# A change to a kernel

A Trainium2 kernel in raw Bass. Each change is traced through the code before it is run; then its result is given, and at the end why.

## The inputs

The reference program's inputs, by name, type and shape:

~~~text
x: float32 [12500, 256]
src: int32 [200000]
dst: int32 [200000]
L0_gnn_W_pre: float32 [256, 256]
L0_gnn_b_pre: float32 [256]
L0_gnn_W1: float32 [256, 256]
L0_gnn_b1: float32 [256]
L0_gnn_W2: float32 [256, 256]
L0_gnn_b2: float32 [256]
L0_gnn_W_post: float32 [256, 256]
L0_gnn_b_post: float32 [256]
L1_gnn_weight: float32 [256, 256]
L1_gnn_attn_l: float32 [4, 64]
L1_gnn_attn_r: float32 [4, 64]
~~~

## The kernel

This version passes the check below. Parts that the changes do not touch are left out, as marked.

~~~python
import concourse.bass as bass
from concourse import mybir
from contextlib import ExitStack
F32 = mybir.dt.float32
BF16 = mybir.dt.bfloat16
I32 = mybir.dt.int32
ALU = mybir.AluOpType
ACT = mybir.ActivationFunctionType
AX = mybir.AxisListType
P = 128
CPG = 4
WIN = 48
HALF = 2
GPI = 2 * HALF
CPH = CPG * HALF
CPI = 2 * CPH
RING = 4
LAG = 2
FB = 7
EPS = 1e-5
SLOPE = 0.01
def ceil(a, b):
    return -(-a // b)
def build_gnn(nc, x, src, dst, W_pre, b_pre, W1, b1, W2, b2, W_post, b_post, weight, attn_l,
              attn_r, out):
    N, D = x.shape
    E = src.shape[0]
    HEADS, DH = attn_l.shape
    KH = D // P
    TILES = ceil(N, P)
    LAST = N - (TILES - 1) * P
    NP = TILES * P
    ITERS = ceil(E, CPI * P)
    CHUNKS = ITERS * CPI
    GROUPS = ITERS * GPI
    FULL = E // P
    REST = E % P
    RAW = ceil(CHUNKS, P)
    XW = D + HEADS
    BATCHES = TILES // FB
    assert TILES % (2 * FB) == 0 and ITERS == TILES and KH == 2 and HEADS * DH == D
    assert RAW * P >= CHUNKS and GROUPS <= 512 and ITERS % 2 == 0 and LAG == 2
    tab1 = nc.dram_tensor("tab1", (NP, D), F32).ap()
    tab2 = nc.dram_tensor("tab2", (NP, D), F32).ap()
    xtab = nc.dram_tensor("xtab", (NP, XW), F32).ap()
    ltab = nc.dram_tensor("ltab", (NP, HEADS), F32).ap()
    dscr = nc.dram_tensor("dscr", (TILES, P), F32).ap()
    dst_row = dst.rearrange("(a e) -> a e", a=1)
    with ExitStack() as ctx:
        def sb(name, shape, dt=F32):
            return ctx.enter_context(nc.sbuf_tensor(name, shape, dt))
        def sem(name):
            return ctx.enter_context(nc.semaphore(name))
        acc = sb("acc", [P, KH, NP])
        accf = acc[:, :, :].rearrange("p h n -> p (h n)")
        idx = sb("idx", [P, CHUNKS + CPI], I32)
        fdst = sb("fdst", [P, TILES], I32)
        rel = sb("rel", [P, CHUNKS + CPI])
        base_i = sb("base_i", [1, GROUPS], I32)
        base_bc = sb("base_bc", [P, GROUPS])
        iota = sb("iota", [P, P])
        ident = sb("ident", [P, P])
        ones = sb("ones", [P, P])
        ones_b = sb("ones_b", [P, P], BF16)
        dinv = sb("dinv", [P, TILES + 1])
        G = sb("G", [P, RING * CPH, D])
        sel = sb("sel", [P, RING * CPH, WIN])
        selb = sel[:, 0:CPI // 2, :].bitcast(BF16).rearrange("p (j) w -> p (j w)")\
            .rearrange("p (j w) -> p j w", w=WIN)
        stage = sb("stage", [P, RING * CPH], I32)
        Wc = sb("Wc", [P, KH, D])
        W2s = sb("W2s", [P, KH, D])
        Wp = sb("Wp", [P, KH, D])
        Wx = sb("Wx", [P, KH, D + 2 * HEADS])
        bc_bc = sb("bc_bc", [P, D])
        bp_bc = sb("bp_bc", [P, D])
        b1c = sb("b1c", [P, KH])
        b2c = sb("b2c", [P, KH])
        xin = sb("xin", [P, 2, FB, D])
        h = sb("h", [P, 2, D])
        hT = sb("hT", [P, 2, KH, P])
        tsb = sb("tsb", [P, 2, D])
        tab = sb("tab", [P, 2, FB, D])
        diag = sb("diag", [P, P])
        tmp = sb("tmp", [P, KH, P])
        z = sb("z", [P, KH, P])
        xo = sb("xo", [P, D + 2 * HEADS])
        stats = sb("stats", [P, FB, KH, 6])
        mv = sb("mv", [P, 2, FB, 2])
        rs = sb("rs", [P, 2, 4, FB])
        drs = accf[:, 0:3 * TILES].rearrange("p (a t) -> p a t", a=3)
        degr = accf[0:TILES, 4 * TILES:4 * TILES + P]
        nrm = sb("nrm", [P, 2, 2, FB])
# ... lines 94 to 96 left out
        ob = Gf[:, 2 * FB * XW:2 * FB * (XW + D)].rearrange("p (q f w) -> p q f w", q=2, f=FB)
        wt = tab[:, 0, :, :]
        att = tab[:, 1, :, 0:DH]
        lg = sb("lg", [P, 2, FB, HEADS])
        fst = sb("fst", [P, 2, 2, FB], I32)
        sm = sb("sm", [P, 6, FB, HEADS])
        sr = sb("sr", [P, 3, FB])
        RW = RAW * P
# ... lines 105 to 123 left out
        agg = [ctx.enter_context(nc.psum_tensor(f"agg{i}", [P, 512], F32)) for i in range(2)]
        pD = ctx.enter_context(nc.psum_tensor("pD", [P, 512], F32))
        pA = [ctx.enter_context(nc.psum_tensor(f"pA{i}", [P, 512], F32)) for i in range(2)]
        pT = [ctx.enter_context(nc.psum_tensor(f"pT{i}", [P, 512], F32)) for i in range(2)]
        pX = ctx.enter_context(nc.psum_tensor("pX", [P, 512], F32))
# ... lines 129 to 143 left out
        s_wcc = sem("s_wcc")
        d_sel = [sem("d_sel0"), sem("d_sel1")]
        d_agg = sem("d_agg")
        d_add = sem("d_add")
        s_dout = sem("s_dout")
        s_din = sem("s_din")
        s_degT = sem("s_degT")
        s_deg = sem("s_deg")
        s_degc = sem("s_degc")
        s_droot = sem("s_droot")
        s_gate = sem("s_gate")
        s_dve = sem("s_dve")
        p_x = [sem("p_x0"), sem("p_x1")]
        p_var = sem("p_var")
        p_sd = sem("p_sd")
        p_ln = sem("p_ln")
        p_h = sem("p_h")
        p_hT = sem("p_hT")
        p_hTc = sem("p_hTc")
# ... lines 163 to 165 left out
        p_tT = sem("p_tT")
        p_acc = sem("p_acc")
        p_w = [sem("p_w0"), sem("p_w1")]
        p_dve = sem("p_dve")
        g_idx = [sem(f"g_idx{s}") for s in range(RING)]
        g_in = [sem(f"g_in{s}") for s in range(RING)]
        g_sel = [sem(f"g_sel{s}") for s in range(RING)]
        g_agg = sem("g_agg")
        g_add = sem("g_add")
        c_diag = sem("c_diag")
        c_dbc = sem("c_dbc")
        c_tmp = sem("c_tmp")
        c_z = sem("c_z")
        c_a = sem("c_a")
        c1_tab = sem("c1_tab")
        c1_tT = sem("c1_tT")
        c1_acc = sem("c1_acc")
        c1_w = sem("c1_w")
        c2_x = sem("c2_x")
        c2_x1 = sem("c2_x1")
# ... lines 186 to 211 left out
        def hold(eng, name, signal, value):
            eng.wait_ge(signal, value)
            eng.sem_inc(s_passed[name], 1)
        def cols(t):
            return bass.ds(t * P, P)
        def staged(c, s):
            return c * (ITERS // 2 + (s < 2)) + 1
        def iterations(eng, body):
            for r in range(2):
                body(r, r, False)
            with eng.Fori(1, ITERS // 2) as u:
                for r in range(2):
                    body(u * 2 + r, r, True, u)
        @block.sync
        def _(sp):
# ... lines 227 to 238 left out
            for o, i in ((wpre, W_pre), (w1s, W1), (W2s[:, :, :], W2), (Wp[:, :, :], W_post),
                         (Wx[:, :, 0:D], weight)):
                sp.dma_start(o, i.rearrange(kpd, p=P)).then_inc(s_wload, 16)
            sp.dma_start(bp_bc[:, :], b_post.rearrange("(a d) -> a d", a=1).to_broadcast([P, D])).then_inc(s_wload, 16)
            for a, w in enumerate((attn_r, attn_l)):
                sp.dma_start(attn[:, a, :], w.rearrange("(a h) d -> a (h d)", a=1).to_broadcast([P, D])).then_inc(s_wload, 16)
            with nc.allow_non_contiguous_dma(reason="three bias columns of 256 values"):
                for o, i in ((b1c[:, :], b1), (b2c[:, :], b2), (bpre_c, b_pre)):
                    sp.dma_start(o, i.rearrange("(k p) -> p k", p=P)).then_inc(s_bload, 16)
            def load_batch(n, b, tiles):
                sp.dma_start(xin[:, b, 0:tiles, :],
                             x[bass.ds(n * (FB * P), tiles * P), :].rearrange("(t p) d -> p t d", p=P))\
                  .then_inc(p_x[b], 16)
            def store_batch(n, b):
                sp.dma_start(tab1[bass.ds(n * (FB * P), FB * P), :].rearrange("(t p) d -> p t d", p=P),
                             tab[:, b, :, :]).then_inc(p_w[b], 16)
            load_batch(0, 0, FB)
            load_batch(1, 1, FB)
            sp.wait_ge(s_deg, 1)
            sp.dma_start(dscr.rearrange("t p -> (t p)").unsqueeze(0), deg[0:1, :]).then_inc(s_dout, 16)
            sp.wait_ge(s_dout, 16)
            sp.dma_start(degr, dscr).then_inc(s_din, 16)
            def sequence(i, loads):
                for b in range(2):
                    sp.wait_ge(p_h, i * (2 * FB) + FB * (b + 1))
                    if loads[b]:
                        load_batch(i * 2 + 2 + b, b, loads[b])
                    sp.wait_ge(p_tab, i * (2 * FB) + FB * (b + 1))
                    store_batch(i * 2 + b, b)
            SEQS = BATCHES // 2
            with sp.Fori(0, SEQS - 2) as i:
                sequence(i, (FB, FB))
            sequence(SEQS - 2, (FB, FB - 1))
            sp.dma_start(xin[0:LAST, 1, FB - 1, :], x[(TILES - 1) * P:N, :]).then_inc(p_x[1], 16)
            sequence(SEQS - 1, (0, 0))
            with sp.Fori(0, TILES) as t:
                sp.wait_ge(c1_tab, t + 1)
                sp.dma_start(tab2[cols(t), :], tab[:, 0, 0, :]).then_inc(c1_w, 16)
            sp.dma_start(xin[:, 0, 0, :], x[0:P, :]).then_inc(c2_x, 16)
            def store_x(t):
                sp.wait_ge(c2_xo, t + 1)
                sp.dma_start(xtab[cols(t), :], xo[:, 0:XW]).then_inc(c2_w, 16)
                sp.dma_start(ltab[cols(t), :], xo[:, XW:XW + HEADS]).then_inc(c2_w, 16)
            with sp.Fori(0, TILES - 2) as t:
                sp.wait_ge(c2_x1, t + 1)
                sp.dma_start(xin[:, 0, 0, :], x[cols(t + 1), :]).then_inc(c2_x, 16)
                store_x(t)
            t = TILES - 2
            sp.wait_ge(c2_x1, t + 1)
            sp.dma_start(xin[0:LAST, 0, 0, :], x[(t + 1) * P:N, :]).then_inc(c2_x, 16)
            store_x(t)
            store_x(t + 1)
            def store_out(b, q, tiles):
                sp.dma_start(out[bass.ds(b * FB * P, tiles * P), :].rearrange("(t p) d -> p t d", p=P),
                             ob[:, q, 0:tiles, :]).then_inc(f_out[q], 16)
            with sp.Fori(0, BATCHES // 2 - 1) as j:
                for q in range(2):
                    sp.wait_ge(f_ob, 2 * j + q + 1)
# ... lines 297 to 305 left out
        def _(pool):
            pool.memset(ones[:, :], 1.0)
            pool.memset(ones_b[:, :], 1.0)
            pool.memset(ident[:, :], 0.0).then_inc(s_const, 1)
            pool.iota(iota[:, :], [[1, P]], base=0, channel_multiplier=0,
                      allow_small_or_imprecise_dtypes=True).then_inc(s_const, 1)
            pool.wait_ge(s_const, 2)
            pool.affine_select(out=ident[:, :], in_=ident[:, :], compare_op=ALU.not_equal, fill=1.0,
                               base=0, pattern=[[-1, P]], channel_multiplier=1).then_inc(s_const, 1)
            pool.iota(gchk[:, 1, :].rearrange("p (i g) -> p i g", g=GPI), [[P, ITERS], [0, GPI]],
                      base=(1 - LAG) * P, channel_multiplier=0,
                      allow_small_or_imprecise_dtypes=True).then_inc(s_gate, 1)
            def gather(to, table, index):
                return pool.indirect_dma_start(out=to, out_offset=None, in_=table,
                                               in_offset=bass.IndirectOffsetOnAxis(ap=index, axis=0))
            pool.wait_ge(s_flag, 1)
# ... lines 322 to 324 left out
            with pool.If(bad == 0):
                for c, table in enumerate((tab1, tab2)):
                    if c:
                        pool.wait_ge(c1_w, 16 * TILES + 16)
                    with pool.Fori(0, ITERS // 2) as u:
                        for s in range(RING):
# ... lines 331 to 333 left out
            with pool.Else():
                for c, table in enumerate((tab1, tab2)):
                    if c:
                        pool.wait_ge(c1_w, 16 * TILES + 16)
                    with pool.Fori(0, FULL + (REST > 0)) as k:
                        hold(pool, "pool", w_idx, k + (c * (FULL + (REST > 0)) + 1))
# ... lines 340 to 348 left out
        def _(act):
            def relu_ln(o, i, b, m):
                return act.activation(o, i, ACT.Relu, bias=nrm[:, b, 1, m:m + 1], scale=nrm[:, b, 0, m:m + 1])
            def root(b, n, var, sd, at):
                act.wait_ge(var, at)
                act.activation(rs[:, b, 1, 0:n], rs[:, b, 0, 0:n], ACT.Sqrt).then_inc(sd, 1)
            root(0, FB, p_var, p_sd, 1)
            act.wait_ge(s_degc, 1)
            act.activation(drs[:, 1, :], drs[:, 0, :], ACT.Sqrt).then_inc(s_droot, 1)
            def sequence(i, first, last):
                done = i * (2 * FB)
                for m in range(2 * FB + 2):
                    if m == 5:
                        root(1, FB, p_var, p_sd, i * 2 + 2)
                    if m < 2 * FB:
                        if m % FB == 0:
                            act.wait_ge(p_ln, i * 2 + m // FB + 1)
                        relu_ln(h[:, m % 2, :], xin[:, m // FB, m % FB, :], m // FB, m % FB).then_inc(p_h, 1)
                    if 1 <= m <= 2 * FB:
                        act.wait_ge(p_hT, done + m)
                        act.copy(hT[:, (m - 1) % 2, :, :].rearrange("p k n -> p (k n)"),
                                 pT[(m - 1) % 2][:, 0:D]).then_inc(p_hTc, 1)
                    if m >= 2:
                        n = m - 2
                        if n % FB == 0 and not first:
                            act.wait_ge(p_w[n // FB], 16 * i)
                        act.wait_ge(p_t, done + n + 1)
                        act.activation(tab[:, n // FB, n % FB, :], tsb[:, n % 2, :], ACT.Copy,
                                       scale=dinv[:, bass.ds(i * (2 * FB) + n, 1)]).then_inc(p_tab, 1)
                    if m == 2 * FB - 1 and not last:
                        root(0, FB, p_var, p_sd, i * 2 + 3)
            sequence(0, True, False)
            with act.Fori(1, BATCHES // 2 - 1) as i:
                sequence(i, False, False)
            sequence(BATCHES // 2 - 1, False, True)
            for b in range(2):
                act.wait_ge(p_w[b], 16 * (BATCHES // 2))
            act.sem_inc(c1_w, 16)
            act.sem_inc(c2_w, 32)
            act.wait_ge(s_bload, 48)
            act.wait_ge(s_flag, 1)
            def tile_relu(c, t):
                T = t + c * TILES
                b = b2c if c else b1c
                act.wait_ge(c_tmp, T + 1)
                act.activation(z[:, 0, :], tmp[:, 0, :], ACT.Relu, bias=b[:, 0:1])
                act.activation(z[:, 1, :], tmp[:, 1, :], ACT.Relu, bias=b[:, 1:2]).then_inc(c_z, 1)
            def tile_rest(c, t):
                T = t + c * TILES
                if c == 0:
                    act.wait_ge(c1_w, t * 16 + 16)
                    act.wait_ge(c_a, T + 1)
                    act.activation(tab[:, 0, 0, :], pA[0][:, 0:D], ACT.Copy,
                                   scale=dinv[:, bass.ds(t, 1)]).then_inc(c1_tab, 1)
                    act.wait_ge(c1_tT, t + 1)
                    act.copy(acc[:, :, cols(t)], pT[0][:, 0:D].rearrange("p (k n) -> p k n", k=KH))\
                       .then_inc(c1_acc, 1)
                else:
                    root(0, 1, c2_var, c2_sd, t + 1)
                    act.wait_ge(c2_ln, t + 1)
                    relu_ln(h[:, 0, :].rearrange("p (k n) -> p k n", k=KH), acc[:, :, cols(t)], 0, 0)\
                        .then_inc(c2_h, 1)
                    act.wait_ge(c2_hT, t + 1)
                    act.copy(hT[:, 0, :, :].rearrange("p k n -> p (k n)"), pT[0][:, 0:D]).then_inc(c2_hTc, 1)
                    act.wait_ge(c2_w, t * 32 + 32)
                    act.wait_ge(c2_px, t + 1)
                    act.copy(xo[:, :], pX[:, 0:D + 2 * HEADS]).then_inc(c2_xo, 1)
            bad = act.value_load(flag_i[0:1, 0:1], min_val=0, max_val=1)
            with act.If(bad == 0):
                for c in range(2):
                    def put(i, r):
                        for q in range(2):
                            n = 2 * r + q
                            act.copy(stage[:, CPH * n:CPH * (n + 1)],
                                     idx[:, bass.ds(i * CPI + q * CPH, CPH)]).then_inc(g_idx[n], 1)
                    def iteration(i, r, consuming, u=0):
                        if consuming:
                            tile_relu(c, i - LAG)
                        if consuming or c or r:
                            act.wait_ge(g_agg, i * GPI + c * GROUPS)
                        put(i + 1, 1 - r)
                        if consuming:
                            tile_rest(c, i - LAG)
# ... lines 432 to 438 left out
            with act.Else():
                for c in range(2):
                    C = FULL + (REST > 0)
                    act.copy(stage[:, 0:1], idx[:, 0:1]).then_inc(w_idx, 1)
                    with act.Fori(1, C) as k:
                        act.wait_ge(w_done, k + c * C)
                        act.copy(stage[:, 0:1], idx[:, bass.ds(k, 1)]).then_inc(w_idx, 1)
                    with act.Fori(0, TILES) as t:
                        tile_relu(c, t)
                        tile_rest(c, t)
            def put_f(b, q):
                act.copy(fst[:, q, 0, :], fdst[:, bass.ds(b * FB, FB)])
                act.copy(fst[:, q, 1, :], idx[:, bass.ds(b * FB, FB)]).then_inc(f_idx[q], 1)
            put_f(0, 0)
            put_f(1, 1)
            def exps(j, q):
                act.wait_ge(f_sh, 2 * j + q + 1)
                act.activation(sm[:, 3, :, :], sm[:, 2, :, :], ACT.Exp).then_inc(f_e, 1)
# ... lines 457 to 464 left out
        def _(pe):
            def transposes(to, of, last):
                for k in range(KH):
                    ins = pe.transpose(to[:, k * P:(k + 1) * P], of(k), ident[:, :])
                ins.then_inc(last, 1)
            def dense(to, lhsT, w, last):
                n = w.shape[-1]
                for k in range(KH):
                    ins = pe.matmul(to[:, 0:n], lhsT(k), w[:, k, :], start=(k == 0), stop=(k == KH - 1))
                ins.then_inc(last, 1)
# ... lines 475 to 490 left out
            pe.wait_ge(s_viol, 1)
            pe.matmul(pX[0:1, 0:1], fsum[:, 4:5], ones[:, 0:1], start=True, stop=True).then_inc(s_vsum, 1)
            pe.wait_ge(s_wload, 16 * 8)
            for k in range(KH):
                for m in range(KH):
                    ins = pe.transpose(pT[k][:, m * P:(m + 1) * P], wpre[:, m, k * P:(k + 1) * P], ident[:, :])
            ins.then_inc(s_wT, 1)
            pe.wait_ge(s_wTc, 1)
# ... lines 499 to 503 left out
            for k in range(KH):
                ins = pe.matmul(pD[:, 0:D], bpre_c[:, k:k + 1].to_broadcast([P, P]), w1s[:, k, :],
                                start=(k == 0), stop=(k == KH - 1))
            ins.then_inc(s_wc, 1)
            pe.wait_ge(s_flag, 1)
            bad = pe.value_load(flag_i[0:1, 0:1], min_val=0, max_val=1)
            with pe.If(bad == 0):
                with pe.Fori(0, ITERS) as i:
                    for g in range(GPI):
                        if g % HALF == 0:
                            pe.wait_ge(d_sel[g // HALF], i + 1)
                        pe.wait_ge(d_add, i * GPI + (g + 1))
                        for j in range(CPG):
                            ins = pe.matmul(agg[g % 2][:, 0:WIN], ones_b[:, :], selb[:, g * CPG + j, :],
                                            start=(j == 0), stop=(j == CPG - 1))
                        ins.then_inc(d_agg, 1)
            pe.wait_ge(s_din, 16)
            pe.transpose(pX[:, 0:TILES], degr, ident[0:TILES, 0:TILES]).then_inc(s_degT, 1)
            def sequence(i):
                done = i * (2 * FB)
                for m in range(2 * FB + 2):
                    if m < 2 * FB:
                        pe.wait_ge(p_h, done + m + 1)
                        transposes(pT[m % 2], lambda k: h[:, m % 2, k * P:(k + 1) * P], p_hT)
                    if 1 <= m <= 2 * FB:
                        q = (m - 1) % 2
                        pe.wait_ge(p_hTc, done + m)
                        dense(pA[q], lambda k: hT[:, q, k, :], Wc[:, :, :], p_a)
                    if m >= 2:
                        n = m - 2
                        pe.wait_ge(p_tab, done + n + 1)
                        transposes(agg[n % 2], lambda k: tab[:, n // FB, n % FB, k * P:(k + 1) * P], p_tT)
            pe.wait_ge(s_wcc, 1)
            with pe.Fori(0, BATCHES // 2) as i:
                sequence(i)
            pe.wait_ge(p_acc, TILES)
            def spread(c, t):
                pe.wait_ge(c_diag, t + (c * (TILES + 1) + 1))
                pe.matmul(pD[:, 0:P], ones[:, :], diag[:, :], start=True, stop=True).then_inc(c_dbc, 1)
            def project(c, t):
                pe.wait_ge(c_z, t + (c * TILES + 1))
                dense(pA[0], lambda k: z[:, k, :], (Wp if c else W2s)[:, :, :], c_a)
            def turn(c, t):
                if c == 0:
                    pe.wait_ge(c1_tab, t + 1)
                    transposes(pT[0], lambda k: tab[:, 0, 0, k * P:(k + 1) * P], c1_tT)
                else:
                    pe.wait_ge(c2_h, t + 1)
                    transposes(pT[0], lambda k: h[:, 0, k * P:(k + 1) * P], c2_hT)
            def attention(c, t):
                if c:
                    pe.wait_ge(c2_hTc, t + 1)
                    dense(pX, lambda k: hT[:, 0, k, :], Wx[:, :, :], c2_px)
            def consume(c, t):
                for step in (spread, project, turn, attention):
                    step(c, t)
            def group(c, i, r, g, u):
                s = 2 * r + g // HALF
                if g % HALF == 0:
                    pe.wait_ge(g_sel[s], u + staged(c, s))
                    pe.wait_ge(g_in[s], u * (16 * CPH) + (c * (ITERS // 2) + 1) * 16 * CPH)
                pe.wait_ge(g_add, i * GPI + (c * GROUPS + g + 1))
                first = 2 * r * CPH + g * CPG
                for k in range(KH):
                    for j in range(first, first + CPG):
                        ins = pe.matmul(agg[g % 2][:, k * WIN:(k + 1) * WIN],
                                        G[:, j, k * P:(k + 1) * P], sel[:, j, :],
                                        start=(j == first), stop=(j == first + CPG - 1))
                ins.then_inc(g_agg, 1)
            with pe.If(bad == 0):
                for c in range(2):
                    order = ({0: spread, 1: project, 2: turn}, {0: spread, 1: project, 3: turn, 4: attention})[c]
                    def iteration(i, r, consuming, u=0):
                        for g in range(GPI + 1):
                            if consuming and g in order:
                                order[g](c, i - LAG)
                            if g < GPI:
                                group(c, i, r, g, u)
                    iterations(pe, iteration)
                    with pe.Fori(TILES - LAG, TILES) as t:
                        consume(c, t)
            with pe.Else():
                for c in range(2):
                    C = FULL + (REST > 0)
                    with pe.Fori(0, C) as k:
                        pe.wait_ge(w_in, k * 16 + (c * C + 1) * 16)
                        transposes(pT[0], lambda m: G[:, 0, m * P:(m + 1) * P], w_T)
                    with pe.Fori(0, TILES) as t:
                        consume(c, t)
        @block.vector
        def _(dve):
            class Chain:
                def __init__(self, sem, at=0):
                    self.sem, self.at = sem, at
                def __call__(self, ins, more=0, apart=False):
                    self.at += 1
                    ins.then_inc(self.sem, 1)
                    if apart:
                        hold(dve, "dve", self.sem, self.at + more)
                    else:
                        dve.wait_ge(self.sem, self.at + more)
            link = Chain(s_dve)
            dve.memset(raw_s, 0)
            dve.memset(raw_d, 0).then_inc(s_pad, 1)
# ... lines 608 to 640 left out
            dve.wait_ge(s_vsum, 1)
            dve.tensor_scalar(flag_i[0:1, 0:1], pX[0:1, 0:1], 0.0, None, ALU.is_gt).then_inc(s_flag, 1)
            link(dve.memset(rel[:, FULL + (REST > 0):], -1.0))
            if REST:
# ... lines 645 to 667 left out
            bad = dve.value_load(flag_i[0:1, 0:1], min_val=0, max_val=1)
            def polish(to, r, v, t, step):
                step(dve.tensor_tensor(t, r, r, ALU.mult))
                step(dve.tensor_tensor(t, t, v, ALU.mult))
                step(dve.tensor_scalar(t, t, -0.5, 1.5, ALU.mult, ALU.add))
                step(dve.tensor_tensor(to, r, t, ALU.mult))
            def variance(b, n, var):
                dve.tensor_scalar(rs[:, b, 0, 0:n], mv[:, b, 0:n, 1], EPS, None, ALU.add).then_inc(var, 1)
            def rstd(b, n, sd, at, link, last):
                dve.wait_ge(sd, at)
                link(dve.reciprocal(rs[:, b, 2, 0:n], rs[:, b, 1, 0:n]))
                polish(nrm[:, b, 0, 0:n], rs[:, b, 2, 0:n], rs[:, b, 0, 0:n], rs[:, b, 3, 0:n], link)
                dve.scalar_tensor_tensor(out=nrm[:, b, 1, 0:n], in0=mv[:, b, 0:n, 0], scalar=-1.0,
                                         in1=nrm[:, b, 0, 0:n], op0=ALU.mult, op1=ALU.mult).then_inc(last, 1)
            def moments(b, tiles, of, chain, more):
                for m in tiles:
                    for k in range(KH):
                        ins = dve.bn_stats(stats[:, m, k, :], of(m, k))
                chain(ins, more, apart=True)
                for m in tiles:
                    ins = dve.bn_aggr(mv[:, b, m, :], stats[:, m, :, :])
                return ins
            def of_batch(b):
                return lambda m, k: xin[:, b, m, k * P:(k + 1) * P]
            PAIRS = [range(m, min(m + 2, FB)) for m in range(0, FB, 2)]
# ... lines 693 to 700 left out
            def select(to, i, s, q, last):
                dve.tensor_tensor(to[:, s * CPH:(s + 1) * CPH, :],
                                  rel[:, bass.ds(i * CPI + q * CPH, CPH)].unsqueeze(2).to_broadcast([P, CPH, WIN]),
                                  iota[:, 0:WIN].unsqueeze(1).to_broadcast([P, CPH, WIN]),
                                  ALU.is_equal).then_inc(last, 1)
            def windows(g, n):
                _, values = nc.values_load_multi_w_load_instructions(
                    base_i[0:1, bass.ds(g, n)], engines=[mybir.EngineType.DVE], min_val=0,
                    max_val=NP - WIN, skip_runtime_bounds_check_because="bases are node numbers, held at NP - WIN")
                return values
            with dve.If(bad == 0):
                select(selb, 0, 0, 0, d_sel[0])
                select(selb, 0, 1, 1, d_sel[1])
                dve.sem_inc(d_add, 2)
                with dve.Fori(0, ITERS) as i:
                    at = windows(i * GPI, GPI)
                    for g in range(GPI):
                        b = at[g]
                        dve.wait_ge(d_agg, i * GPI + (g + 1))
                        dve.wait_ge(d_add, i * GPI + (g + 2))
                        dve.tensor_tensor(acc[:, 1, bass.ds(b, WIN)], acc[:, 1, bass.ds(b, WIN)],
                                          agg[g % 2][:, 0:WIN], ALU.add).then_inc(d_add, 1)
                        if g % HALF == HALF - 1:
                            select(selb, i + 1, g // HALF, g // HALF, d_sel[g // HALF])
                dve.wait_ge(d_add, GROUPS + 2)
            with dve.Else():
                with dve.Fori(0, E) as e:
                    n = dve.value_load(dst_row[0:1, bass.ds(e, 1)], min_val=0, max_val=N - 1)
                    dve.tensor_scalar(acc[:, 1, bass.ds(n, 1)], acc[:, 1, bass.ds(n, 1)], 1.0, None, ALU.add)\
                       .then_inc(w_deg, 1)
                    dve.wait_ge(w_deg, e + 1)
            dve.sem_inc(s_deg, 1)
            dve.wait_ge(s_degT, 1)
            dve.tensor_copy(drs[:, 0, :], pX[:, 0:TILES]).then_inc(s_degc, 1)
            dve.wait_ge(s_droot, 1)
            dve.memset(dinv[:, TILES:], 0.0)
            link(dve.reciprocal(drs[:, 1, :], drs[:, 1, :]))
            polish(dinv[:, 0:TILES], drs[:, 1, :], drs[:, 0, :], drs[:, 2, :], link)
            def sequence(i, last):
                done = i * (2 * FB)
                chain = Chain(p_dve)
                more = i * 20 + 10
                for m in range(2 * FB + 2):
                    if 1 <= m <= 2 * FB:
                        q = (m - 1) % 2
                        dve.wait_ge(p_a, done + m)
                        dve.tensor_tensor(tsb[:, q, :], pA[q][:, 0:D], bc_bc[:, :], ALU.add).then_inc(p_t, 1)
                    if m >= 2:
                        n = m - 2
                        dve.wait_ge(p_tT, done + n + 1)
                        dve.tensor_copy(acc[:, :, cols(done + n)],
                                        agg[n % 2][:, 0:D].rearrange("p (k n) -> p k n", k=KH)).then_inc(p_acc, 1)
                    for b, at in ((1, 0), (0, 9)):
                        if b == 0 and last:
                            continue
                        if m == at:
                            dve.wait_ge(p_x[b], 16 * i + (16 if b else 32) + (16 if b and last else 0))
                        if at <= m < at + len(PAIRS):
                            ins = moments(b, PAIRS[m - at], of_batch(b), chain, more)
                            if m == at + len(PAIRS) - 1:
                                chain(ins, more)
                                variance(b, FB, p_var)
                        if m == (5 if b else 2 * FB):
                            rstd(b, FB, p_sd, i * 2 + (2 if b else 3), lambda x: chain(x, more), p_ln)
                assert chain.at == (10 if last else 20)
            with dve.Fori(0, BATCHES // 2 - 1) as i:
                sequence(i, False)
            sequence(BATCHES // 2 - 1, True)
            dve.wait_ge(p_acc, TILES)
            def diagonal(t):
                dve.tensor_scalar(diag[:, :], ident[:, :], dinv[:, bass.ds(t, 1)], None, ALU.mult)\
                   .then_inc(c_diag, 1)
            def scaled(c, t):
                T = t + c * TILES
                dve.wait_ge(c_dbc, T + 1)
                dve.tensor_tensor(tmp[:, :, :], acc[:, :, cols(t)],
                                  pD[:, 0:P].unsqueeze(1).to_broadcast([P, KH, P]), ALU.mult).then_inc(c_tmp, 1)
                diagonal(t + 1)
            def residual(c, t):
                T = t + c * TILES
                if c:
                    chain = Chain(c2_dve)
                    more = t * 9
                    dve.wait_ge(c2_x, 16 * t + 16)
                    chain(dve.tensor_tensor(tsb[:, 0, :], xin[:, 0, 0, :], bp_bc[:, :], ALU.add), more)
                    dve.wait_ge(c_a, T + 1)
                    chain(dve.tensor_tensor(acc[:, :, cols(t)],
                                            pA[0][:, 0:D].rearrange("p (k n) -> p k n", k=KH),
                                            tsb[:, 0, :].rearrange("p (k n) -> p k n", k=KH), ALU.add), more)
                    dve.sem_inc(c2_x1, 1)
                    chain(moments(0, range(1), lambda m, k: acc[:, k, cols(t)], chain, more), more)
                    variance(0, 1, c2_var)
                    rstd(0, 1, c2_sd, t + 1, lambda x: chain(x, more), c2_ln)
                    assert chain.at == 9
            with dve.If(bad == 0):
                dve.sem_inc(g_add, 2)
                for c in range(2):
                    if c:
                        dve.wait_ge(c1_acc, TILES)
                        dve.wait_ge(c_diag, TILES + 1)
                    diagonal(0)
                    for q in range(2):
                        select(sel, 0, q, q, g_sel[q])
                    def iteration(i, r, consuming, u=0):
                        if consuming:
                            dve.wait_ge(g_add, i * GPI + (c * GROUPS + 2))
                            scaled(c, i - LAG)
                        at = windows(i * GPI, GPI)
                        for g in range(GPI):
                            if g % HALF == 0:
                                s = 2 * (1 - r) + g // HALF
                                select(sel, i + 1, s, g // HALF, g_sel[s])
                            n = i * GPI + (c * GROUPS + g)
                            dve.wait_ge(g_agg, n + 1)
                            dve.wait_ge(g_add, n + 2)
                            dve.tensor_tensor(acc[:, :, bass.ds(at[g], WIN)], acc[:, :, bass.ds(at[g], WIN)],
                                              agg[g % 2][:, 0:KH * WIN].rearrange("p (k n) -> p k n", k=KH),
                                              ALU.add).then_inc(g_add, 1)
                            if consuming and g == 1:
                                residual(c, i - LAG)
                    iterations(dve, iteration)
                    dve.wait_ge(g_add, (c + 1) * GROUPS + 2)
                    with dve.Fori(TILES - LAG, TILES) as t:
                        scaled(c, t)
                        residual(c, t)
            with dve.Else():
                C = FULL + (REST > 0)
                for c in range(2):
                    if c:
                        dve.wait_ge(c1_acc, TILES)
                        dve.wait_ge(c_diag, TILES + 1)
                    def edges(k, n):
                        dve.wait_ge(w_T, k + (c * C + 1))
                        dve.tensor_copy(tmp[:, :, :], pT[0][:, 0:D].rearrange("p (k n) -> p k n", k=KH))\
                           .then_inc(w_c, 1)
                        hold(dve, "dve", w_c, k + (c * C + 1))
                        with dve.Fori(0, n) as j:
                            d = dve.value_load(dst_row[0:1, bass.ds(k * P + j, 1)], min_val=0, max_val=N - 1)
                            dve.tensor_tensor(acc[:, :, bass.ds(d, 1)], acc[:, :, bass.ds(d, 1)],
                                              tmp[:, :, bass.ds(j, 1)], ALU.add).then_inc(w_add, 1)
                            dve.wait_ge(w_add, k * P + j + (c * E + 1))
                        dve.sem_inc(w_done, 1)
                    with dve.Fori(0, FULL) as k:
                        edges(k, P)
                    if REST:
                        edges(FULL, REST)
                    diagonal(0)
                    with dve.Fori(0, TILES) as t:
                        scaled(c, t)
                        residual(c, t)
            def attend(j, first):
                chain = Chain(f_dve)
                more = j * 16
                for q in range(2):
                    b = 2 * j + q
                    dve.wait_ge(f_in[q], j * (32 * FB) + 32 * FB)
                    chain(dve.tensor_tensor(sm[:, 0, :, :], xg[:, q, :, D:XW], lg[:, q, :, :], ALU.add), more)
                    chain(dve.scalar_tensor_tensor(out=sm[:, 1, :, :], in0=sm[:, 0, :, :], scalar=SLOPE,
                                                   in1=sm[:, 0, :, :], op0=ALU.mult, op1=ALU.max), more)
                    chain(dve.tensor_reduce(sr[:, 0, :], sm[:, 1, :, :], axis=AX.X, op=ALU.max), more)
                    dve.tensor_tensor(sm[:, 2, :, :], sm[:, 1, :, :],
                                      sr[:, 0, :].unsqueeze(2).to_broadcast([P, FB, HEADS]), ALU.subtract)\
                       .then_inc(f_sh, 1)
                    dve.wait_ge(f_e, 2 * j + q + 1)
                    chain(dve.tensor_reduce(sr[:, 1, :], sm[:, 3, :, :], axis=AX.X, op=ALU.add), more)
                    chain(dve.reciprocal(sr[:, 2, :], sr[:, 1, :]), more)
                    chain(dve.tensor_tensor(sm[:, 4, :, :], sm[:, 3, :, :],
                                            sr[:, 2, :].unsqueeze(2).to_broadcast([P, FB, HEADS]), ALU.mult), more)
                    for f in range(FB):
                        ins = dve.tensor_tensor(wt[:, f, :].rearrange("p (h d) -> p h d", h=HEADS),
                                                xg[:, q, f, 0:D].rearrange("p (h d) -> p h d", h=HEADS),
                                                sm[:, 4, f, :].unsqueeze(2).to_broadcast([P, HEADS, DH]), ALU.mult)
                    chain(ins, more)
                    chain(dve.tensor_reduce(att[:, :, :], wt[:, :, :].rearrange("p f (h d) -> p f d h", h=HEADS),
# ... lines 875 to 887 left out
_INS = ["x", "src", "dst", "L0_gnn_W_pre", "L0_gnn_b_pre", "L0_gnn_W1", "L0_gnn_b1", "L0_gnn_W2",
        "L0_gnn_b2", "L0_gnn_W_post", "L0_gnn_b_post", "L1_gnn_weight", "L1_gnn_attn_l",
        "L1_gnn_attn_r"]
def kernel(**inputs):
# ... lines 892 to 897 left out
    for name in _INS:
        a = _np.ascontiguousarray(inputs[name])
        arrays[f"in_{name}_dram"] = a
        args.append(nc.dram_tensor(f"in_{name}_dram", a.shape, _mybir.dt.from_np(a.dtype), kind="ExternalInput").ap())
    args.append(nc.dram_tensor("out_0_dram", inputs["x"].shape, F32, kind="ExternalOutput").ap())
# ... lines 903 to 906 left out
~~~

## The check

Each version is built for the chip and then run in the instruction-level simulator with its race detector on. The run must end, and the outputs must be finite and agree with the reference within bounds. A version can fail by a data race, a semaphore race, a deadlock, NaN or inf, wrong values, a read of memory that it has not written, or a refusal by the build. The simulator fills memory that was never written with NaN and refuses most reads of bytes that still belong to an earlier tile.

## Change 1, to the kernel above

~~~diff
--- before.py
+++ after.py
@@ -9,7 +9,7 @@
 AX = mybir.AxisListType
 P = 128
 CPG = 4
-WIN = 48
+WIN = 40
 HALF = 2
 GPI = 2 * HALF
 CPH = CPG * HALF
@@ -45,6 +45,7 @@
     xtab = nc.dram_tensor("xtab", (NP, XW), F32).ap()
     ltab = nc.dram_tensor("ltab", (NP, HEADS), F32).ap()
     dscr = nc.dram_tensor("dscr", (TILES, P), F32).ap()
+    drows = nc.dram_tensor("drows", (TILES, P), F32).ap()
     dst_row = dst.rearrange("(a e) -> a e", a=1)
     with ExitStack() as ctx:
         def sb(name, shape, dt=F32):
@@ -62,7 +63,7 @@
         ident = sb("ident", [P, P])
         ones = sb("ones", [P, P])
         ones_b = sb("ones_b", [P, P], BF16)
-        dinv = sb("dinv", [P, TILES + 1])
+        dinv = sb("dinv", [P, TILES])
         G = sb("G", [P, RING * CPH, D])
         sel = sb("sel", [P, RING * CPH, WIN])
         selb = sel[:, 0:CPI // 2, :].bitcast(BF16).rearrange("p (j) w -> p (j w)")\
@@ -81,7 +82,8 @@
         hT = sb("hT", [P, 2, KH, P])
         tsb = sb("tsb", [P, 2, D])
         tab = sb("tab", [P, 2, FB, D])
-        diag = sb("diag", [P, P])
+        drow = sb("drow", [P, P])
+        dbc = sb("dbc", [P, P])
         tmp = sb("tmp", [P, KH, P])
         z = sb("z", [P, KH, P])
         xo = sb("xo", [P, D + 2 * HEADS])
@@ -150,6 +152,10 @@
         s_degT = sem("s_degT")
         s_deg = sem("s_deg")
         s_degc = sem("s_degc")
+        s_dinv = sem("s_dinv")
+        s_dinvT = sem("s_dinvT")
+        s_drow = sem("s_drow")
+        s_drowd = sem("s_drowd")
         s_droot = sem("s_droot")
         s_gate = sem("s_gate")
         s_dve = sem("s_dve")
@@ -172,7 +178,6 @@
         g_sel = [sem(f"g_sel{s}") for s in range(RING)]
         g_agg = sem("g_agg")
         g_add = sem("g_add")
-        c_diag = sem("c_diag")
         c_dbc = sem("c_dbc")
         c_tmp = sem("c_tmp")
         c_z = sem("c_z")
@@ -271,19 +276,35 @@
             sequence(SEQS - 2, (FB, FB - 1))
             sp.dma_start(xin[0:LAST, 1, FB - 1, :], x[(TILES - 1) * P:N, :]).then_inc(p_x[1], 16)
             sequence(SEQS - 1, (0, 0))
-            with sp.Fori(0, TILES) as t:
+            sp.wait_ge(s_drow, 1)
+            sp.dma_start(drows, drow[0:TILES, :]).then_inc(s_drowd, 16)
+            sp.wait_ge(s_drowd, 16)
+            def load_dinv(t):
+                sp.dma_start(dbc[:, :], drows[bass.ds(t, 1), :].to_broadcast([P, P])).then_inc(c_dbc, 16)
+            load_dinv(0)
+            with sp.Fori(0, TILES - 1) as t:
+                sp.wait_ge(c_tmp, t + 1)
+                load_dinv(t + 1)
                 sp.wait_ge(c1_tab, t + 1)
                 sp.dma_start(tab2[cols(t), :], tab[:, 0, 0, :]).then_inc(c1_w, 16)
+            sp.wait_ge(c_tmp, TILES)
+            load_dinv(0)
+            sp.wait_ge(c1_tab, TILES)
+            sp.dma_start(tab2[cols(TILES - 1), :], tab[:, 0, 0, :]).then_inc(c1_w, 16)
             sp.dma_start(xin[:, 0, 0, :], x[0:P, :]).then_inc(c2_x, 16)
             def store_x(t):
                 sp.wait_ge(c2_xo, t + 1)
                 sp.dma_start(xtab[cols(t), :], xo[:, 0:XW]).then_inc(c2_w, 16)
                 sp.dma_start(ltab[cols(t), :], xo[:, XW:XW + HEADS]).then_inc(c2_w, 16)
             with sp.Fori(0, TILES - 2) as t:
+                sp.wait_ge(c_tmp, t + (TILES + 1))
+                load_dinv(t + 1)
                 sp.wait_ge(c2_x1, t + 1)
                 sp.dma_start(xin[:, 0, 0, :], x[cols(t + 1), :]).then_inc(c2_x, 16)
                 store_x(t)
             t = TILES - 2
+            sp.wait_ge(c_tmp, t + (TILES + 1))
+            load_dinv(t + 1)
             sp.wait_ge(c2_x1, t + 1)
             sp.dma_start(xin[0:LAST, 0, 0, :], x[(t + 1) * P:N, :]).then_inc(c2_x, 16)
             store_x(t)
@@ -383,6 +404,7 @@
             sequence(BATCHES // 2 - 1, False, True)
             for b in range(2):
                 act.wait_ge(p_w[b], 16 * (BATCHES // 2))
+            act.sem_inc(c_z, 1)
             act.sem_inc(c1_w, 16)
             act.sem_inc(c2_w, 32)
             act.wait_ge(s_bload, 48)
@@ -519,6 +541,8 @@
                         ins.then_inc(d_agg, 1)
             pe.wait_ge(s_din, 16)
             pe.transpose(pX[:, 0:TILES], degr, ident[0:TILES, 0:TILES]).then_inc(s_degT, 1)
+            pe.wait_ge(s_dinv, 1)
+            pe.transpose(pX[0:TILES, 0:P], dinv[:, :], ident[:, :]).then_inc(s_dinvT, 1)
             def sequence(i):
                 done = i * (2 * FB)
                 for m in range(2 * FB + 2):
@@ -537,11 +561,8 @@
             with pe.Fori(0, BATCHES // 2) as i:
                 sequence(i)
             pe.wait_ge(p_acc, TILES)
-            def spread(c, t):
-                pe.wait_ge(c_diag, t + (c * (TILES + 1) + 1))
-                pe.matmul(pD[:, 0:P], ones[:, :], diag[:, :], start=True, stop=True).then_inc(c_dbc, 1)
             def project(c, t):
-                pe.wait_ge(c_z, t + (c * TILES + 1))
+                pe.wait_ge(c_z, t + (c * TILES + 2))
                 dense(pA[0], lambda k: z[:, k, :], (Wp if c else W2s)[:, :, :], c_a)
             def turn(c, t):
                 if c == 0:
@@ -555,7 +576,7 @@
                     pe.wait_ge(c2_hTc, t + 1)
                     dense(pX, lambda k: hT[:, 0, k, :], Wx[:, :, :], c2_px)
             def consume(c, t):
-                for step in (spread, project, turn, attention):
+                for step in (project, turn, attention):
                     step(c, t)
             def group(c, i, r, g, u):
                 s = 2 * r + g // HALF
@@ -572,7 +593,7 @@
                 ins.then_inc(g_agg, 1)
             with pe.If(bad == 0):
                 for c in range(2):
-                    order = ({0: spread, 1: project, 2: turn}, {0: spread, 1: project, 3: turn, 4: attention})[c]
+                    order = ({1: project, 2: turn}, {1: project, 3: turn, 4: attention})[c]
                     def iteration(i, r, consuming, u=0):
                         for g in range(GPI + 1):
                             if consuming and g in order:
@@ -733,9 +754,11 @@
             dve.wait_ge(s_degT, 1)
             dve.tensor_copy(drs[:, 0, :], pX[:, 0:TILES]).then_inc(s_degc, 1)
             dve.wait_ge(s_droot, 1)
-            dve.memset(dinv[:, TILES:], 0.0)
             link(dve.reciprocal(drs[:, 1, :], drs[:, 1, :]))
-            polish(dinv[:, 0:TILES], drs[:, 1, :], drs[:, 0, :], drs[:, 2, :], link)
+            polish(dinv[:, :], drs[:, 1, :], drs[:, 0, :], drs[:, 2, :], link)
+            dve.sem_inc(s_dinv, 1)
+            dve.wait_ge(s_dinvT, 1)
+            dve.tensor_copy(drow[0:TILES, :], pX[0:TILES, 0:P]).then_inc(s_drow, 1)
             def sequence(i, last):
                 done = i * (2 * FB)
                 chain = Chain(p_dve)
@@ -767,15 +790,12 @@
                 sequence(i, False)
             sequence(BATCHES // 2 - 1, True)
             dve.wait_ge(p_acc, TILES)
-            def diagonal(t):
-                dve.tensor_scalar(diag[:, :], ident[:, :], dinv[:, bass.ds(t, 1)], None, ALU.mult)\
-                   .then_inc(c_diag, 1)
             def scaled(c, t):
                 T = t + c * TILES
-                dve.wait_ge(c_dbc, T + 1)
+                dve.wait_ge(c_dbc, T * 16 + 16)
+                dve.wait_ge(c_z, T + 1)
                 dve.tensor_tensor(tmp[:, :, :], acc[:, :, cols(t)],
-                                  pD[:, 0:P].unsqueeze(1).to_broadcast([P, KH, P]), ALU.mult).then_inc(c_tmp, 1)
-                diagonal(t + 1)
+                                  dbc[:, :].unsqueeze(1).to_broadcast([P, KH, P]), ALU.mult).then_inc(c_tmp, 1)
             def residual(c, t):
                 T = t + c * TILES
                 if c:
@@ -797,8 +817,6 @@
                 for c in range(2):
                     if c:
                         dve.wait_ge(c1_acc, TILES)
-                        dve.wait_ge(c_diag, TILES + 1)
-                    diagonal(0)
                     for q in range(2):
                         select(sel, 0, q, q, g_sel[q])
                     def iteration(i, r, consuming, u=0):
@@ -810,14 +828,14 @@
                             if g % HALF == 0:
                                 s = 2 * (1 - r) + g // HALF
                                 select(sel, i + 1, s, g // HALF, g_sel[s])
+                            if consuming and g == 1:
+                                residual(c, i - LAG)
                             n = i * GPI + (c * GROUPS + g)
                             dve.wait_ge(g_agg, n + 1)
                             dve.wait_ge(g_add, n + 2)
                             dve.tensor_tensor(acc[:, :, bass.ds(at[g], WIN)], acc[:, :, bass.ds(at[g], WIN)],
                                               agg[g % 2][:, 0:KH * WIN].rearrange("p (k n) -> p k n", k=KH),
                                               ALU.add).then_inc(g_add, 1)
-                            if consuming and g == 1:
-                                residual(c, i - LAG)
                     iterations(dve, iteration)
                     dve.wait_ge(g_add, (c + 1) * GROUPS + 2)
                     with dve.Fori(TILES - LAG, TILES) as t:
@@ -828,7 +846,6 @@
                 for c in range(2):
                     if c:
                         dve.wait_ge(c1_acc, TILES)
-                        dve.wait_ge(c_diag, TILES + 1)
                     def edges(k, n):
                         dve.wait_ge(w_T, k + (c * C + 1))
                         dve.tensor_copy(tmp[:, :, :], pT[0][:, 0:D].rearrange("p (k n) -> p k n", k=KH))\
@@ -844,7 +861,6 @@
                         edges(k, P)
                     if REST:
                         edges(FULL, REST)
-                    diagonal(0)
                     with dve.Fori(0, TILES) as t:
                         scaled(c, t)
                         residual(c, t)
~~~

### Trace

1. Diff by hunk.
 - `WIN` goes 48 to 40, which resizes `sel`, `selb`, the `agg` columns and the `windows` bound.
 - `drows` is new in DRAM. `dinv` loses its spare column. `diag` is replaced by `drow` and `dbc`.
 - Semaphores `s_dinv`, `s_dinvT`, `s_drow`, `s_drowd` are new, and `c_diag` is gone.
 - SP writes `drows`, then loads one broadcast row per tile into `dbc`, 16 on `c_dbc` each.
 - ACT adds 1 to `c_z`.
 - PE gains a transpose of `dinv` into `pX` and loses `spread`; `project` waits one higher.
 - DVE drops the memset and `diagonal`, and gains the `drow` copy. `scaled` waits on `c_dbc` in sixteens and on `c_z`. `residual` moves ahead of the g=1 add.

2. Shapes under `WIN = 40`. `sel` is [128, 32, 40]. `selb` takes 8 rows of 40 fp32, which is 640 bf16, or 16 rows of 40, and g*4+j reaches 15. In `agg`, k*40 ends at 80 and the add reads `0:KH * WIN` = 80. The base is bounded by NP-40, so base+40 stays within NP. Do the edges still fit? ITERS == TILES gives about 2048 edge slots per 128 nodes, so a group of 512 edges spans about 32 nodes when degrees are even. A group that overflows should raise `flag_i`, which selects the Else branches, but the lines that compute it are left out. Space: `sel` shrinks by 32*8*4 = 1024 bytes, `drow` and `dbc` add 1024, and `diag` gives back 512, so SBUF use falls.

3. Producing `drow`. The last `polish` step into `dinv[:, :]` goes through `link`, which waits on its completion, and `sem_inc(s_dinv, 1)` comes after that wait. The sequencer increment therefore cannot precede the data. PE then writes `pX[0:TILES, 0:P]` from a [128, TILES] input with a 128-wide identity, so the output is [TILES, 128] and its shape is legal. TILES is at most 128, since `degr` uses TILES partitions. Could DVE still be reading the old `pX[:, 0:TILES]`? That copy increments `s_degc`, ACT waits on it and signals `s_droot`, and DVE waits on `s_droot` before the reciprocal; the copy is complete. DVE reads the new `pX` only after `s_dinvT`. PE next writes `pX` in `attention`, after `p_acc` reaches TILES from later DVE instructions on a FIFO queue.

4. Can the new PE wait on `s_dinv` close a cycle? DVE needs `s_degT`, which PE issues just before, and `s_droot`. ACT reaches the latter after `root(0, ...)` at `p_var` 1. That first variance sits in left-out DVE lines before the degree work and needs no PE sequence work in the printed order. ACT enters its own `sequence` only afterward. No cycle.

5. The DRAM hop. SP waits `s_drow` 1, writes `drows`, waits `s_drowd` 16, then issues `load_dinv(0)`. The Trainium skill's DMA page says a DMA reading what an earlier one wrote must be preceded by a wait on the first one's full completion; this wait does that. The source is one DRAM row broadcast to 128 partitions, as `b_post` is. A source may repeat. The dynamic row is at most TILES-1.

6. Counting `c_dbc`. Load 0 gives 16. In the first loop t=0 waits `c_tmp` 1 and loads row 1 (32); the last trip t=TILES-2 loads row TILES-1 (16*TILES). Then `c_tmp` TILES lets row 0 be reloaded (16*TILES+16). The second loop at t=0 waits TILES+1 and loads row 1; t=TILES-3 loads TILES-2, and the tail loads TILES-1 behind 2*TILES-1. The total is 2*TILES loads, and `scaled` T waits 16T+16. Are two loads ever in flight on `c_dbc`? Load T+1 follows `c_tmp` T+1, which `scaled` T raises on completing, and `scaled` T itself waited for the full load T. Both the WAR on `dbc` and the shared-semaphore hazard are covered.

7. The `tmp` WAR formerly rode on PE: `spread` T was behind `project` T-1, which waited on `c_z`. Now `scaled` T waits `c_z` T+1. With the extra one from ACT, T=0 needs 1, T=1 needs 2 (relu 0 done), and the last needs 2*TILES. `project` T waits T+2, meaning relu T done: 2 at T=0, 2*TILES+1 at the end. Could relu 0's increment stand in for the extra one? Relu 0 waits `c_tmp` 1, which needs `scaled` 0, which needs `c_z` 1. Ordered.

8. Waits removed with `diag`. `c_diag` TILES+1 guarded only the rewriting of `diag`, which is gone. `dinv[:, TILES:]` was read only by `diagonal(t+1)`. In the Else path, `edges` for c=1 rewrites `tmp` after `c1_acc` TILES, which ACT raises after every c=0 relu. `pA[0]` for T is rewritten behind `c_z`, behind `c_tmp`, behind `scaled` T on DVE, which follows `residual` T-1 and its chained waits. For c=0, its ACT reader precedes the relu of the next tile in FIFO.

9. The moved `residual` for c=1, iteration i, tile i-2. At g=1 DVE has issued add 0 and waits `c_a` T+1. PE runs group 0, then `project` at g=1 before group 1. Does `project` need the g=1 add? It needs `c_z`, from relu after `scaled`. Group 0 needs `g_add` up to the second-to-last add only, plus selects and gathers of the previous trip. `rstd` waits `c2_sd`: ACT has waited `g_agg` i*4+GROUPS, the previous trip's groups, then `put`, then `root`. Its preceding `tile_rest` needs attention of the previous trip at PE g=4, already behind all four groups whose adds DVE performed. That closes without add 1.

10. Does the move expose acc overlap? `residual` writes columns below (i-1)*128, while the gate built from `base=(1 - LAG) * P` bounds the windows of groups that hold edges at (i-1)*128 or above. Its comparison is left out, but the move does not change which trip touches which tile. `at[g]` registers are loaded earlier and `residual` loads none.

11. SP as a serial point, c=1. Trip t: `c_tmp`, load t+1, `c2_x1` t+1, xin load, `c2_xo` t+1, stores. `scaled` t+1 needs load t+1, already issued before SP blocks on tile t's output. Load t+2 waits on tile t's `xo`, whose producers in pipeline trip t+2 never need `scaled` t+2, which is two trips later. For c=0, load t+1 precedes `c1_tab` t+1, and tile t's tab needs only `project` t. At the boundary, row 0 is reloaded before `c1_tab` TILES. In the drain the order is scaled, residual per tile, and the same argument holds. In the Else path the tiles run serially and each `dbc` load is already issued.

12. Weighing. The riskiest new access is the overwrite of `dbc` by DMA while `scaled` may read it; `sp.wait_ge(c_tmp, t + 1)` closes it, as `T * 16 + 16` closes the read. The next riskiest, the moved `residual`, is fed by `project` ahead of group 1. Remaining doubt lies in left-out aliases and flag lines under the narrower window. The forecast is that the version will pass.

Verdict before the run: it passes the check (chance of passing: 86 in 100).

### Result

The version passed the check.

## Why change 1 passed

A near version failed with a data race:

~~~text
RaceCondition: Single-core race (core 0)
WRITE(tmp) without proper synchronization with prior op READ(tmp) which is Activation instruction #892, but this WRITE is only synchronized with Activation instructions through #890.
Prior Instruction I-1111 : ACT Activation wait:S[c_tmp]>=R[Activation_tmp_1108] out=[dt.float32@z_set:[[256, 128], [1, 128]]] in=[dt.float32@tmp_set:[[256, 128], [1, 128]], dt.float32@b1c_set:[[2, 128], [1, 1]], 1, 0] func=ActivationFunctionType.Relu 
[cut]
~~~

From that version to this one:

~~~diff
--- before.py
+++ after.py
@@ -405,4 +405,5 @@
             for b in range(2):
                 act.wait_ge(p_w[b], 16 * (BATCHES // 2))
+            act.sem_inc(c_z, 1)
             act.sem_inc(c1_w, 16)
             act.sem_inc(c2_w, 32)
@@ -562,5 +563,5 @@
             pe.wait_ge(p_acc, TILES)
             def project(c, t):
-                pe.wait_ge(c_z, t + (c * TILES + 1))
+                pe.wait_ge(c_z, t + (c * TILES + 2))
                 dense(pA[0], lambda k: z[:, k, :], (Wp if c else W2s)[:, :, :], c_a)
             def turn(c, t):
@@ -793,4 +794,5 @@
                 T = t + c * TILES
                 dve.wait_ge(c_dbc, T * 16 + 16)
+                dve.wait_ge(c_z, T + 1)
                 dve.tensor_tensor(tmp[:, :, :], acc[:, :, cols(t)],
                                   dbc[:, :].unsqueeze(1).to_broadcast([P, KH, P]), ALU.mult).then_inc(c_tmp, 1)
~~~

The easiest place to break is `tmp`. `scaled` on DVE overwrites it, while the two relus of `tile_relu` on ACT read it.

In the kernel before the change, `scaled` T waited for `c_dbc` from PE's `spread`. On PE's queue that matmul stood behind `project` T-1, which had waited for `c_z`, so relu T-1 was done. The change makes `c_dbc` a DMA count. SP issues load T behind `c_tmp` T, which shows that `scaled` T-1 wrote `tmp`, not that ACT has read it.

In the near version `scaled` itself had only the `c_dbc` wait. Its message names a WRITE(tmp) against READ(tmp) by I-1111, a Relu with `b1c_set`, so a c=0 relu. The writer is cut from the message; it is likely the `tensor_tensor` in `scaled`.

This version adds `dve.wait_ge(c_z, T + 1)`. The second relu raises `c_z`, and ACT is a strict FIFO by the Trainium skill's PSUM page. `act.sem_inc(c_z, 1)` pays for T=0, so T+1 means relu T-1 is complete. `project` moves to `t + (c * TILES + 2)`, so it still waits for relu T. The deciding rule, that an overwrite must be ordered after the other engine's read, comes from the message.

On a chip. No chip run of this version is shown, and a pass in the simulator leaves that open.

The trace in hindsight. The forecast was right. Step 7 decided it: it found the order lost with `spread` and counted `c_z` correctly. Step 12 ranked `dbc` as the riskiest access; the near run broke at `tmp`, though step 6's account of `dbc` holds.

Step 11 is false where it says "tile t's tab needs only `project` t". For c=0, `tile_rest` also waits for `c1_w` at `t * 16 + 16`, the store of tile t-1. SP issues that store one trip earlier, so no cycle follows.

Step 4 placed the first variance "before the degree work" from left-out lines. Steps 2 and 10 left the flag and gate lines open. The pass settles these for the tested input in the simulator; whichever `bad` branch it did not take was not run.

To carry over. When a semaphore's producer moves from a compute engine to a DMA, list what its old queue position also ordered, above all reads by a third engine of the buffer that the waiter overwrites, and count the wait that replaces it from its first trip.
